# A change to a kernel

A Trainium2 kernel in raw Bass. Each change is traced through the code before it is run; then its result is given, and at the end why.

## The inputs

From the reference program:

~~~python
kernel_name = 'mk_conv_attn_hybrid_d2_conv_nchw256_r4_00a84d'
~~~

The reference program's inputs, by name, type and shape:

~~~text
x: float32 [4, 64, 16, 16]
L0_conv_Wg: float32 [32, 64]
L0_conv_bg: float32 [32]
L0_conv_Wt: float32 [32, 64]
L0_conv_bt: float32 [32]
L0_conv_Wp: float32 [32, 64]
L0_conv_bp: float32 [32]
L0_conv_Wo: float32 [64, 32]
L0_conv_bo: float32 [64]
L1_attn_W_attn: float32 [64, 192]
L1_attn_W_proj: float32 [64, 64]
L1_ffn_Wr: float32 [64, 8]
L1_ffn_br: float32 [8]
L1_ffn_W1: float32 [8, 64, 64]
L1_ffn_b1: float32 [8, 64]
L1_ffn_g1: float32 [8, 64]
L1_ffn_be1: float32 [8, 64]
L1_ffn_m1: float32 [8, 64]
L1_ffn_v1: float32 [8, 64]
L1_ffn_W2: float32 [8, 64, 64]
L1_ffn_b2: float32 [8, 64]
L1_ffn_g2: float32 [8, 64]
L1_ffn_be2: float32 [8, 64]
L1_ffn_m2: float32 [8, 64]
L1_ffn_v2: float32 [8, 64]
L1_ffn_Wo: float32 [8, 64, 64]
L1_ffn_bo: float32 [8, 64]
~~~

## The kernel

This version passes the check below. Parts that the changes do not touch are left out, as marked.

~~~python
from contextlib import ExitStack
import itertools
import numpy as np
import concourse.bass as bass
from concourse import mybir
F32 = mybir.dt.float32
F32R = mybir.dt.float32r
BF16 = mybir.dt.bfloat16
ALU = mybir.AluOpType
ACT = mybir.ActivationFunctionType
X = mybir.AxisListType.X
P = 128
MASKED = -3.0e38
EPS_LN = 1e-5
EPS_BN = 1e-3
SHAPES = dict(B=4, C=64, CI=32, E=8)
ROWS = {"conv": SHAPES["C"] + 1}
ROLE_THETA, ROLE_PHI, ROLE_Q, ROLE_K = range(4)
PACKS = {
    "conv": (("th4", 256), ("vx", 129), ("g", 65), ("woT", 64)),
    "ident": (("ident", 128), ("roles", 4), ("experts", 8)),
    "attn": (("qk", 256), ("v", 64), ("proj", 64), ("causal", 128), ("bn", 40)),
    "ffn": (("w1", 512), ("w2", 512), ("wo", 256), ("wr", 8), ("br", 8), ("bo", 128)),
}
def columns(pack):
    at, start = {}, 0
    for name, n in PACKS[pack]:
        at[name] = slice(start, start + n)
        start += n
    return at, start
def laid_out(inputs):
    w = {n: np.asarray(inputs[n]) for n in inputs}
    C, CI, E = SHAPES["C"], SHAPES["CI"], SHAPES["E"]
    packs = {}
    for pack in PACKS:
        at, n = columns(pack)
        a = np.zeros((P, n), np.float32)
        packs[pack] = a[0:ROWS.get(pack, P)], {name: a[:, at[name]] for name in at}
    B, N = w["x"].shape[0], w["x"].shape[2] * w["x"].shape[3]
# ... lines 40 to 61 left out
    for half in range(2):
# ... lines 63 to 71 left out
            v["bn"][:, c:c + 4] = w[f"L1_ffn_{n}{i + 1}"].reshape(4, P).T
            if i == 1:
                v["bn"][:, c + 1:c + 4:2] = np.roll(v["bn"][:, c + 1:c + 4:2], C, axis=0)
    v = packs["ffn"][1]
    for half in range(2):
        v["w1"][half * C:half * C + C, :] = w["L1_ffn_W1"].transpose(1, 0, 2).reshape(C, E * C)
        v["wr"][half * C:half * C + C, :] = w["L1_ffn_Wr"]
    for e in range(E):
        rows, c = (e % 2) * C, e // 2 * P + ((e + e // 2) % 2) * C
        v["w2"][rows:rows + C, c:c + C] = w["L1_ffn_W2"][e]
    wo = w["L1_ffn_Wo"].reshape(4, P, C).transpose(1, 0, 2).copy()
    wo[:, 1::2, :] = np.roll(wo[:, 1::2, :], C, axis=0)
    v["wo"][:] = wo.reshape(P, 4 * C)
    v["br"][0, :] = w["L1_ffn_br"]
    for half in range(2):
        for side in range(2):
            v["bo"][half * E:half * E + E, side * C:side * C + C] = w["L1_ffn_bo"]
    return {"x1": x1} | {f"pack_{pack}": packs[pack][0] for pack in packs}
def conv_attention_moe(nc, a):
    B, C, H, W = a["out"].shape
    N = H * W
    CI, E = SHAPES["CI"], SHAPES["E"]
    NB = N // P
    HEADS, HS = 4, C // 4
    PAIRS = E * C // P
    assert (B, C, N, CI, NB, E, PAIRS) == (4, 64, 256, 32, 2, 8, 4)
    SB = 2
    HW = 2 * HS
    CX = 2 * C + 1
    with ExitStack() as ctx:
        def sb(name, shape, dt=F32):
            return ctx.enter_context(nc.sbuf_tensor(name, shape, dt))
        def ps(name, shape):
            return ctx.enter_context(nc.psum_tensor(name, shape, F32))
        def sem(name):
            return ctx.enter_context(nc.semaphore(name))
        packs = {}
# ... lines 109 to 117 left out
        conv_g, conv_woT = packs["conv.g"][0:CI, :], packs["conv.woT"][0:CI, :]
        attn_qk, attn_v, attn_proj = packs["attn.qk"], packs["attn.v"][0:C, :], packs["attn.proj"][0:C, :]
        bn = packs["attn.bn"].rearrange("p (a v q) -> p a v q", a=2, v=5)
        w1, wr = packs["ffn.w1"], packs["ffn.wr"]
        w2 = packs["ffn.w2"].rearrange("p (q k) -> p q k", q=PAIRS)
        wo = packs["ffn.wo"].rearrange("p (q c) -> p q c", q=PAIRS)
        br, bo = packs["ffn.br"][0:1, :], packs["ffn.bo"][0:2 * E, :]
        neg_ident = sb("neg_ident", [P, P])
        minus_hi = sb("minus_hi", [P, P], F32R)
        ident_bf = sb("ident_bf", [P, P], BF16)
        causal_bf = sb("causal_bf", [P, P], BF16)
        ones_r = sb("ones_r", [P, P], F32R)
        ones_f = sb("ones_f", [P, P])
        bn_var = sb("bn_var", [P, 2, PAIRS])
        bn_rs = sb("bn_rs", [P, 2, PAIRS])
        bn_s = sb("bn_s", [P, 2, PAIRS])
        bn_d = sb("bn_d", [P, 2, PAIRS])
        bn_ds = sb("bn_ds", [P, 2, PAIRS])
        bn_c = sb("bn_c", [P, 2, PAIRS])
        wr4 = sb("wr4", [P, E])
        pair_sel = sb("pair_sel", [2 * E, E, C], F32R)
        half = sb("half", [P, 2 * PAIRS])
        warm = sb("warm", [P, 512], BF16)
        def per_batch(name, shape, dt=F32):
            return [sb(f"{name}{b}", shape, dt) for b in range(B)]
        def two(name, shape, dt=F32):
            return [sb(f"{name}{i}", shape, dt) for i in range(2)] * (B // 2)
# ... lines 145 to 155 left out
        ln = [dict(st=per_batch(f"ln{i}_st", [P, NB, 6]), mv=per_batch(f"ln{i}_mv", [P, NB, 2]),
                   var=per_batch(f"ln{i}_var", [P, NB]), rs=per_batch(f"ln{i}_rs", [P, NB]),
                   xs=per_batch(f"ln{i}_xs", [P, NB, 2, C]))
              for i in range(2)]
        xT = per_batch("xT", [P, N])
        x2T = sb("x2T", [P, B, N])
# ... lines 162 to 172 left out
        xsum = [sb(f"xsum{i}", [P, N]) for i in range(B - 2)]
# ... lines 174 to 181 left out
        h2 = sb("h2", [P, PAIRS, B * N])
        o_sb = sb("o_sb", [P, B // SB, N])
        A = ps("A", [P, 3, 512])
        PR = [ps(f"PR{i}", [P, 512]) for i in range(2)]
        Q = [ps(f"Q{i}", [P, 512]) for i in range(2)]
        M = ps("M", [P, 512])
        sums = [A[:, 2, 0:N], M[:, N:2 * N]]
# ... lines 189 to 197 left out
        filled = sem("filled")
# ... lines 199 to 211 left out
        pv2_ps, r2_ok, y2_ok, yT_ps, y_ok, pj_ps, t2_ok = map(
            sem, ("pv2_ps", "r2_ok", "y2_ok", "yT_ps", "y_ok", "pj_ps", "t2_ok"))
        rows_done = sem("rows_done")
        layer_ps, relu_ok = ([sem(f"{name}{s}") for s in range(3)] for name in ("layer_ps", "relu_ok"))
        aff_ok = [sem(f"aff_ok{s}") for s in range(2)]
        xsum_ok = sem("xsum_ok")
        g_ps, g_step, g_exp, g_ok, gT_ps, gT_ok, wb_ps, cw_ps, cw_ok = map(
            sem, ("g_ps", "g_step", "g_exp", "g_ok", "gT_ps", "gT_ok", "wb_ps", "cw_ps", "cw_ok"))
        gated, l3_ps, o_ok = map(sem, ("gated", "l3_ps", "o_ok"))
        FILL = {"loads": 10, 1: 1}
        BATCH_OF = {2.8: 3, 3: 3, 3.05: 3, 3.1: 2, 3.15: 3}
        KEYS_ON_PE = 1
        ATTN_SLOT = {4: 4, 5: 5, 5.1: 5, 5.2: 5, 5.3: 5, 5.5: 6, 5.6: 6, 6: 7, 6.1: 7, 6.2: 7, 7: 8, 7.1: 8, 8: 9, 8.1: 9, 8.15: 9, 9.9: 10, 8.2: 9,
                     8.25: 9, 9: 10, 9.1: 10, 10: 11, 10.2: 11}
        FFN_SLOT = {11.0: 13, 11.1: 13, 11.2: 14, 11.3: 15, 12.0: 16, 12.1: 16, 12.2: 16, 12.3: 16, 13.0: 16}
        FFN_PIECES = {11.0: (0, 0, 0), 11.1: (0, 0, 1), 11.2: (0, 0, 2), 11.3: (0, 0, 3),
                      12.0: (0, 1, 0), 12.1: (0, 1, 1), 12.2: (0, 1, 2), 12.3: (0, 1, 3), 13.0: (1, 0, 0)}
        FRONT_SLOTS = 7
        SLOTS = 1 + ATTN_SLOT[10] + 2 * (B - 1)
        def slot_of(step, b):
            if step in FFN_SLOT:
                return FFN_SLOT[step] if b == 0 else None
            if step in BATCH_OF:
                return FRONT_SLOTS if b == BATCH_OF[step] else None
            if step in (10, 10.2) and (b == 2) != (step == 10.2):
                return None
            if step in (8.15, 8.25, 9.9) and b < B - 1:
                return None
            return ATTN_SLOT[step] + 2 * b
        def schedule(*order):
            for slot in range(FRONT_SLOTS, SLOTS):
                for step in order:
                    for b in range(B):
                        if slot_of(step, b) == slot:
                            yield step, b
        def diagonal(engine, out, m):
            n = m.shape[1]
            return engine.tensor_tensor(out, neg_ident[:, :].unsqueeze(1).to_broadcast([P, n, P]),
                                        m.unsqueeze(2).to_broadcast([P, n, P]), ALU.mult)
        def own_columns(v2_b, start):
            return v2_b[:, :, :, start:start + HS]
        SETS = [(0, 1), (2,), (3,)]
        SCORE_BANKS = [A[:, i, :] for i in range(2)]
        LAYER_BANKS = {(0, 0): (PR, PR), (0, 1): (SCORE_BANKS, PR), (1, 0): (SCORE_BANKS, PR), (1, 1): (SCORE_BANKS, PR),
                       (2, 0): (Q, PR), (2, 1): (Q, PR)}
        AFFINE = {0: (1, 3), 1: (0, 1), 2: ()}
        def order_of(s, i, q):
            return 2 * PAIRS // 2 * (q // 2) + 2 * i + q % 2 if s == 2 else PAIRS * i + q
        def layer(s, i, q):
            return order_of(s, i, q), LAYER_BANKS[s, i][q // 2][q % 2][:, 0:len(SETS[s]) * N]
        def finished(s, i, q):
            if i and q in AFFINE[s]:
                return aff_ok[s], AFFINE[s].index(q) + 1
            if s == 2:
                return relu_ok[s], order_of(s, i, q) + 1
            return relu_ok[s], PAIRS * i + len([p for p in range(q + 1) if not (i and p in AFFINE[s])])
        def columns_of(s):
            return slice(SETS[s][0] * N, (SETS[s][-1] + 1) * N)
        block = ctx.enter_context(nc.Block())
        @block.sync
        def _(sp):
            sp.dma_start(x1[:, 0, :], a["x1"][:, 0, :]).then_inc(x_in[0], 16)
            sp.dma_start(x1[:, 1:B, :], a["x1"][:, 1:B, :]).then_inc(x_in[1], 16)
            sp.dma_start(packs["attn"][:, :], a["pack_attn"]).then_inc(attn_in, 16)
            sp.dma_start(packs["ffn"][:, :], a["pack_ffn"]).then_inc(ffn_in, 16)
            ov = a["out"].rearrange("(s t) c h w -> s (t c) (h w)", t=SB)
            for s in range(B // SB):
                sp.wait_ge(o_ok, s + 1)
                sp.dma_start(ov[s], o_sb[:, s, :]).then_inc(out_done, 16)
            sp.wait_ge(out_done, 16 * (B // SB))
        @block.gpsimd
        def _(pool):
            pool.memset(ones_f[:, :], 1.0).then_inc(filled, 1)
            pool.memset(half[:, :], -0.5).then_inc(filled, 1)
            for i in range(2):
                pool.memset(own_columns(v2[i], HS), 1.0).then_inc(filled, 1)
            def root(i, b):
                pool.wait_ge(ln[i]["s_eps"], b + 1)
                pool.tensor_tensor(ln[i]["rs"][b][:, :], ln[i]["var"][b][:, :], half[:, 0:NB],
                                   ALU.pow).then_inc(ln[i]["s_pow"], 1)
            front = ((1, 0), (1, 1), (1, 2), (3, 0), (1, 3), (3, 1), (3, 2))
            for step, b in itertools.chain(front, schedule(9, 6, 10, 10.2, 7, 3)):
                if step == 1:
                    if b == 0:
                        pool.wait_ge(v_const, 2)
                        pool.wait_ge(filled, 2)
                    pool.wait_ge(m1_ok, b + 1)
                    diagonal(pool, diag1[b][:, :, :], m1[b][:, :]).then_inc(d1_ok, 1)
                if step == 3:
                    root(0, b)
                if step == 7 and b == 0:
                    pool.wait_ge(bn_step, 1)
                    pool.tensor_tensor(bn_rs[:, :, :].rearrange("p a q -> p (a q)"),
                                       bn_var[:, :, :].rearrange("p a q -> p (a q)"), half[:, :],
                                       ALU.pow).then_inc(bn_pow, 1)
                if step == 6:
                    if b > 1:
                        pool.wait_ge(s2t_ps, 2 * (b - 1))
                    pool.wait_ge(m2_ok, NB * b + 1)
                    diagonal(pool, diag2[b][:, :, 0, :], m2[b][:, 0, :]).then_inc(d2a_ok, 1)
                if step == 9:
                    root(1, b)
                if step in (10, 10.2) and 0 < b < B - 1:
                    pool.wait_ge(ln[1]["s_TT"], b + 1)
                    if b > 1:
                        pool.wait_ge(xsum_ok, b - 1)
                    first = (x2T[:, 0, :] if b == 1 else xsum[b - 2][:, :])
                    pool.tensor_tensor(xsum[b - 1][:, :], first, x2T[:, b, :],
                                       ALU.add).then_inc(xsum_ok, 1)
        @block.scalar
        def _(act):
            act.dma_start(packs["conv"][:, :], a["pack_conv"]).then_inc(conv_in, 16)
            act.dma_start(packs["ident"][:, :], a["pack_ident"]).then_inc(ident_in, 16)
            def copy(out, in_):
                return act.activation(out, in_, ACT.Copy)
            act.wait_ge(vx_w, 1)
            copy(conv_vx[:, 0:C], Q[1][0:C + 1, 0:C]).then_inc(vxw_ok, 1)
            def relu(s, i, q):
                n, bank = layer(s, i, q)
                out = (h2 if i else h1)[:, q, columns_of(s)]
                act.wait_ge(layer_ps[s], n + 1)
                act.activation(out, bank, ACT.Relu, bias=bn_c[:, i, q:q + 1],
                               scale=bn_s[:, i, q:q + 1]).then_inc(relu_ok[s], 1)
            def xT_copy(i, b, out, bank):
                act.wait_ge(ln[i]["s_T"], b + 1)
                copy(out, bank[:, 0:N]).then_inc(ln[i]["s_TT"], 1)
            front = ((0, 0), (0.1, 0), (0, 1), (0.1, 1), (0, 2), (0.1, 2), (2, 0), (0, 3), (0.1, 3), (2, 1), (2, 2), (4, 0),
                     (2, 3), (5.1, 0), (5.2, 0), (4, 1), (5.6, 0), (5, 0))
            for step, b in itertools.chain(front, schedule(10.2, 8.2, 11.3, 5.1, 5.2, 10, 5, 11.0, 11.1, 7, 11.2, 12.0, 12.2, 4)):
                if step == 0:
                    act.wait_ge(f_ps, b + 1)
                    copy(f_tmp[b][:, :, :], Q[b % 2][:, :].rearrange("p (t n) -> p t n", t=2)).then_inc(f_rnd, 1)
                if step == 0.1:
                    act.wait_ge(vx_ps, b + 1)
                    copy(vx[b][:, :, :], PR[0][:, 0:NB * CX].rearrange("p (n c) -> p n c", n=NB)).then_inc(vx_ok, 1)
                if step == 2:
                    act.wait_ge(s1t_ps, b + 1)
                    act.activation(p1[b][:, :, :], s1t[b].rearrange("p (n i) -> p n i", n=NB),
                                   ACT.Exp).then_inc(p1_ok, 1)
                if step == 4:
                    xT_copy(0, b, xT[b][:, :], Q[1] if b else PR[1])
                if step == 5:
                    act.wait_ge(v_ps, b + 1)
                    act.wait_ge(filled, 3 + b % 2)
                    if b > 1:
                        act.wait_ge(pv2_ps, b - 1)
                    copy(own_columns(v2[b], 0), vps.rearrange("p (n h d) -> p n h d", n=NB, h=HEADS)).then_inc(v_ok, 1)
                if step == 5.1:
                    if b > 1:
                        act.wait_ge(q_ok, b - 1)
                    act.wait_ge(q_ps, b + 1)
                    copy(qk_tmp[b][:, 0, :], PR[0][:, :]).then_inc(q_rnd, 1)
                if step == 5.2:
                    if b > 1:
                        act.wait_ge(k_ok, b - 1)
                    act.wait_ge(k_ps, b + 1)
                    copy(qk_tmp[b][:, 1, :], PR[1][:, :]).then_inc(k_rnd, 1)
                if step == 5.6 and b < KEYS_ON_PE:
                    act.wait_ge(k_split, b + 1)
                    copy(k_s[b][:, :, :].rearrange("p g n -> p (g n)"), PR[1][:, :]).then_inc(k_ok, 1)
                if step == 7:
                    if b > 1:
                        act.wait_ge(pv2_ps, b - 1)
                    for i, banks in enumerate((slice(0, 1), slice(1, 3))):
                        act.wait_ge(s2t_ps, 2 * b + i + 1)
                        act.activation(p2[b][:, banks, :], A[:, banks, :], ACT.Exp, scale=float(HS) ** -0.5).then_inc(p2_ok, 1)
                if step == 8.2:
                    act.wait_ge(yT_ps, b + 1)
                    copy(yT[b][:, :], yTps).then_inc(y_ok, 1)
                if step in (10, 10.2):
                    xT_copy(1, b, x2T[:, b, :], Q[1])
                if step in FFN_PIECES:
                    act.wait_ge(bn_step, 5)
                    relu(*FFN_PIECES[step])
            relu(1, 0, 0)
            relu(1, 0, 1)
            act.wait_ge(g_step, 2)
            act.activation(ge[:, :, :], gl[:, :, :], ACT.Exp).then_inc(g_exp, 1)
            relu(1, 0, 2)
            relu(1, 0, 3)
            act.wait_ge(gT_ps, 1)
            copy(gwT[:, :], M[0:2 * E, N:2 * N]).then_inc(gT_ok, 1)
            relu(2, 0, 0)
            relu(2, 0, 1)
            relu(1, 1, 2)
            relu(1, 1, 3)
            act.wait_ge(cw_ps, 1)
            copy(cw[:, :], M[:, 0:N]).then_inc(cw_ok, 1)
            relu(2, 1, 0)
# ... lines 401 to 404 left out
            relu(2, 1, 3)
        @block.vector
        def _(v):
            def mul_add(out, in0, scalar, in1):
                return v.scalar_tensor_tensor(out=out, in0=in0, scalar=scalar, in1=in1, op0=ALU.mult, op1=ALU.add)
            v.memset(warm[:, :], 0.0).then_inc(warm_ok, 1)
            v.memset(ones_r[:, :].bitcast(F32), 1.0).then_inc(v_const, 1)
            v.wait_ge(ident_in, 16)
            v.tensor_scalar(neg_ident[:, :], ident, -1.0, None, ALU.mult).then_inc(v_const, 1)
            v.tensor_copy(ident_bf[:, :], ident).then_inc(v_const, 1)
            v.tensor_scalar(minus_hi[:, :], ident, role[ROLE_K], None, ALU.mult).then_inc(v_const, 1)
            def mask_constant():
                v.wait_ge(attn_in, 16)
                v.tensor_copy(causal_bf[:, :], packs["attn.causal"]).then_inc(v_const, 1)
            def norm_parameters(part):
                g, bb, m, var, be = (bn[:, :, j, :] for j in range(5))
                if part == 0:
                    v.wait_ge(attn_in, 16)
                    v.tensor_scalar(bn_var[:, :, :], var, EPS_BN, None, ALU.add).then_inc(bn_step, 1)
                    v.tensor_tensor(bn_d[:, :, :], bb, m, ALU.subtract).then_inc(bn_step, 1)
                    return
                v.wait_ge(bn_pow, 1)
                v.tensor_tensor(bn_s[:, :, :], g, bn_rs[:, :, :], ALU.mult).then_inc(bn_step, 1)
                v.wait_ge(bn_step, 3)
                v.tensor_tensor(bn_ds[:, :, :], bn_d[:, :, :], bn_s[:, :, :], ALU.mult).then_inc(bn_step, 1)
                v.wait_ge(bn_step, 4)
                v.tensor_tensor(bn_c[:, :, :], bn_ds[:, :, :], be, ALU.add).then_inc(bn_step, 1)
            def expert_weights():
                v.wait_ge(ffn_in, 16)
                v.tensor_copy(pair_sel[:, :, :], packs["ident.experts"][0:2 * E, :].unsqueeze(2).to_broadcast([2 * E, E, C]))\
                    .then_inc(sel_ok, 1)
                v.tensor_scalar(wr4[:, :], wr, 1.0 / B, None, ALU.mult).then_inc(wr_ok, 1)
            def layer_norm(i, b, t, ready):
                l = ln[i]
                v.wait_ge(ready, b + 1)
                for n in range(NB):
                    v.bn_stats(l["st"][b][:, n, :], t[:, n, :]).then_inc(l["s_stats"], 1)
                for n in range(NB):
                    v.wait_ge(l["s_stats"], NB * b + n + 1)
                    v.bn_aggr(l["mv"][b][:, n, :], l["st"][b][:, n, :]).then_inc(l["s_aggr"], 1)
                v.wait_ge(l["s_aggr"], NB * (b + 1))
                v.tensor_scalar(l["var"][b][:, :], l["mv"][b][:, :, 1], EPS_LN, None, ALU.add).then_inc(l["s_eps"], 1)
            def affine(s, i, q):
                n, bank = layer(s, i, q)
                v.wait_ge(layer_ps[s], n + 1)
                v.wait_ge(bn_step, 5)
                v.tensor_scalar(h2[:, q, columns_of(s)], bank, bn_s[:, i, q:q + 1], bn_c[:, i, q:q + 1], ALU.mult,
                                ALU.add).then_inc(aff_ok[s], 1)
            def normed(i, b, t):
                l = ln[i]
                v.wait_ge(l["s_pow"], b + 1)
                for n in range(NB):
                    v.tensor_scalar(l["xs"][b][:, n, :, :], t[:, n, :].unsqueeze(1).to_broadcast([P, 2, C]),
                                    l["mv"][b][:, n, 0:1], l["rs"][b][:, n:n + 1],
                                    ALU.subtract, ALU.mult).then_inc(l["s_xs"], 1)
            front = ((0, 0), (1, 0), (0, 1), (0, 2), (1, 1), (1, 2), (2, 0), (0, 3), (3, 0), (3.05, 0), (1, 3), (3.1, 0),
                     (3, 1), (3.05, 1), (3, 2), (3.1, 1), (5.1, 0), (3, 3), (3.05, 2))
            for step, b in itertools.chain(front, schedule(8.1, 6, 6.1, 6.2, 3.1, 5.1, 5.3, 3.05, 3.15, 9, 12.1, 9.1, 12.3, 8,
# ... lines 463 to 499 left out
                if step == 6:
                    v.wait_ge(s2a_ps, b + 1)
                    v.tensor_reduce(m2[b][:, 0, :], A[:, 0, :].rearrange("p (h j) -> p h j", h=HEADS), X,
                                    ALU.max).then_inc(m2_ok, 1)
                if step == 6.1:
                    v.wait_ge(s2b_ps, 2 * (b + 1))
                    v.tensor_reduce(m2[b][:, 1, :].rearrange("p (g t) -> p t g", t=2),
                                    A[:, 1:3, :].rearrange("p t (g j) -> p t g j", g=2), X,
                                    ALU.max).then_inc(m2_ok, 1)
                if step == 6.2:
                    if b > 1:
# ... lines 511 to 515 left out
                if step == 8.1:
# ... lines 517 to 519 left out
                    v.tensor_tensor(y2[b][:, :, :, :], pv2[:, :, :, 0:HS],
                                    r2[b][:, :, :].unsqueeze(3).to_broadcast([P, NB, HEADS, HS]),
                                    ALU.mult).then_inc(y2_ok, 1)
                if step == 9:
                    v.wait_ge(pj_ps, b + 1)
                    v.tensor_tensor(t2[b][:, :, :], Q[0][:, 0:NB * C].rearrange("p (n c) -> p n c", n=NB),
                                    t1[b][:, :, :], ALU.add).then_inc(t2_ok, 1)
                    layer_norm(1, b, t2[b], t2_ok)
                if step == 9.1:
# ... lines 529 to 532 left out
            logits = M[:, 0:NB * E].rearrange("p (n e) -> p n e", n=NB)
            v.tensor_reduce(gm[:, :], logits, X, ALU.max).then_inc(g_step, 1)
            v.wait_ge(g_step, 1)
            v.tensor_tensor(gl[:, :, :], logits, gm[:, :].unsqueeze(2).to_broadcast([P, NB, E]),
                            ALU.subtract).then_inc(g_step, 1)
            v.wait_ge(g_exp, 1)
            v.tensor_reduce(gs[:, :], ge[:, :, :], X, ALU.add).then_inc(g_step, 1)
            v.wait_ge(g_step, 3)
            v.reciprocal(gr[:, :], gs[:, :]).then_inc(g_step, 1)
            v.wait_ge(g_step, 4)
            v.tensor_tensor(gws[:, :, 0, :].bitcast(F32R), ge[:, :, :], gr[:, :].unsqueeze(2).to_broadcast([P, NB, E]),
                            ALU.mult).then_inc(g_step, 1)
            v.wait_ge(g_step, 5)
            for n in range(NB):
                v.scalar_tensor_tensor(out=gws[:, n, 1, :], in0=ge[:, n, :], scalar=gr[:, n:n + 1],
                                       in1=gws[:, n, 0, :], op0=ALU.mult, op1=ALU.subtract).then_inc(g_ok, 1)
            for q in AFFINE[1]:
                affine(1, 1, q)
            for s in range(B // SB):
                for q in range(PAIRS):
                    v.wait_ge(wb_ps, q // 2 + 1)
                    h = h2[:, q, SB * N * s:SB * N * (s + 1)].rearrange("p (b n) -> p b n", b=SB)
                    gate = A[:, q // 2, (q % 2) * N:(q % 2 + 1) * N].unsqueeze(1).to_broadcast([P, SB, N])
                    for expert_set in ((0,), (1, 2))[s]:
                        v.wait_ge(*finished(expert_set, 1, q))
                    if q in AFFINE[s]:
                        v.scalar_tensor_tensor(out=h, in0=h, scalar=0.0, in1=gate, op0=ALU.max, op1=ALU.mult)\
                            .then_inc(gated, 1)
                    else:
                        v.tensor_tensor(h, h, gate, ALU.mult).then_inc(gated, 1)
            v.wait_ge(cw_ok, 1)
            for s in range(B // SB):
                v.wait_ge(l3_ps, s + 1)
                v.tensor_tensor(o_sb[:, s, :], sums[s], cw[:, :], ALU.add).then_inc(o_ok, 1)
        @block.tensor
        def _(pe):
            def mm(out, lhsT, rhs, start=True, stop=True, **k):
                return pe.matmul(out, lhsT, rhs, start=start, stop=stop, **k)
            def keep_busy(step, bank):
                for _ in range(FILL[step]):
                    mm(bank, warm[:, 0:P], warm[:, 0:bank.shape[-1]])
            pe.wait_ge(warm_ok, 1)
            keep_busy("loads", M[:, :])
            pe.wait_ge(conv_in, 16)
            mm(Q[1][0:C + 1, 0:C], conv_g, conv_woT).then_inc(vx_w, 1)
            logits = [M[:, n * E:(n + 1) * E] for n in range(NB)]
            def transposed(i, b, bank):
                pe.wait_ge(ln[i]["s_xs"], NB * (b + 1))
                for n in range(NB):
                    last = pe.transpose(bank[:, n * P:(n + 1) * P],
                                        ln[i]["xs"][b][:, n, :, :].rearrange("p t c -> p (t c)"), ident)
                last.then_inc(ln[i]["s_T"], 1)
            def residual(*batches):
                pe.wait_ge(t2_ok, batches[-1] + 1)
                for n in range(NB):
                    for b in batches:
                        side = (b % SB) * C
                        mm(sums[b // SB][side:side + C, n * P:(n + 1) * P], t2[b][:, n, :], ident, start=(n == 0),
                           stop=False)
            def first_layer(s, q):
                n, bank = layer(s, 0, q)
                if s == 0 and q > 1:
                    pe.wait_ge(*finished(0, 0, q - 2))
                elif s == 1:
                    pe.wait_ge(*finished(0, 1, q))
                elif s == 2 and q > 1:
                    pe.wait_ge(*finished(1, 1, q))
                copy = slice((q % 2) * C, (q % 2) * C + C)
                mm(bank, w1[copy, q * P:(q + 1) * P],
                   x2T[copy, :, :].rearrange("p b n -> p (b n)")[:, columns_of(s)]).then_inc(layer_ps[s], 1)
            def second_layer(s, q):
                pe.wait_ge(*finished(s, 0, q + 1))
                if s == 0 and q == 0:
                    pe.wait_ge(p2_ok, 2 * B)
                for pair in (q, q + 1):
                    bank = layer(s, 1, pair)[1]
                    for e in range(2):
                        rows = slice(e * C, e * C + C)
                        to = ((e + pair) % 2) * C
                        last = mm(bank[to:to + C, :], w2[rows, pair, to:to + C], h1[rows, pair, columns_of(s)])
                    last.then_inc(layer_ps[s], 1)
            front = ((0, 0), (0.1, 0), (0, 1), (0.1, 1), (1, 0), (0, 2), (0.1, 2), (2, 0), (1, 1), (2.1, 0), (1, 2), (0, 3),
                     (0.1, 3), (2, 1), (3, 0), (1, 3), (2.1, 1), (2, 2), (2.1, 2), (3, 1), (2, 3), (3, 2), (4, 0), (2.1, 3),
                     (5.1, 0), (3, 3), (5, 0), (4, 1), (5.5, 0))
            for step, b in itertools.chain(front, schedule(8, 8.15, 10.2, 6, 8.2, 8.25, 5.1, 5, 10, 11.0, 7, 7.1, 9, 11.2,
                                                           12.0, 12.2, 9.9, 4)):
                if step == 0:
                    pe.wait_ge(x_in[min(b, 1)], 16)
                    if b == 1:
                        pe.wait_ge(vxw_ok, 1)
                    if b > 1:
                        pe.wait_ge(f_split, 2 * (b - 1))
# ... lines 625 to 644 left out
                if step == 2:
                    pe.wait_ge(f_split, 2 * (3 if b == 1 else b + 1))
                    if b > 1:
                        pe.wait_ge(p1_ok, b - 1)
# ... lines 649 to 711 left out
                def rows(s, h, cols):
                    return s[b][64 * (h % 2):64 * (h % 2) + 64, h // 2, cols]
                def scores(bank, t, g, left, right, left_cols, right_cols, start):
                    return mm(bank[:, g, :], rows(left, 2 * g + t, left_cols), rows(right, 2 * g + t, right_cols),
                              start=start, stop=False)
                def mask(out, left, right, heads, stop):
                    return mm(out, left[:, :], right[:, :].unsqueeze(1).to_broadcast([P, heads, P]), start=False,
                              stop=stop)
# ... lines 720 to 744 left out
                if step == 7:
# ... lines 746 to 749 left out
                    scores(wide[1], 1, 0, k_s, q_s, first, both, True)
                    scores(mixed[:, 0, :, :], 0, 1, k_s, q_s, second, second, False).then_inc(rows_done, 1)
                    scores(wide[1], 1, 1, k_s, q_s, first, both, False)
                    scores(wide[0], 0, 0, k_s, q_s, first, both, True)
# ... lines 754 to 760 left out
                if step == 7.1:
# ... lines 762 to 769 left out
                    mm(A[:, 2, :].rearrange("p (h i) -> p h i", h=HEADS), ones_r[:, :], diag2[b][:, :, 1, :],
                       start=False).then_inc(s2t_ps, 1)
                if step == 8:
                    if b == 0:
# ... lines 774 to 798 left out
                    pe.wait_ge(y_ok, b + 1)
                    for n in range(NB):
                        for t in range(2):
                            last = mm(Q[0][t * C:(t + 1) * C, n * C:(n + 1) * C],
                                      yT[b][:, n * P + t * C:n * P + (t + 1) * C], attn_proj)
                    last.then_inc(pj_ps, 1)
                if step in (8.15, 8.25):
                    residual(int(step == 8.25))
                if step == 9.9:
                    pe.wait_ge(xsum_ok, B - 2)
                    pe.wait_ge(wr_ok, 1)
                    pe.wait_ge(y_ok, B)
                    for n in range(NB):
                        mm(logits[n], xsum[B - 3][0:C, n * P:(n + 1) * P], wr4[0:C, :], start=(n == 0), stop=False)
                        mm(logits[n], ones_f[0:1, :], br, start=False, stop=False)
                if step in (10, 10.2):
                    pe.wait_ge(p1_ok, B)
                    pe.wait_ge(ln[0]["s_TT"], B)
                    if b > 0:
                        pe.wait_ge(ln[1]["s_TT"], b)
                    if b == B - 1:
                        pe.wait_ge(t2_ok, B)
                    transposed(1, b, Q[1])
                if step in FFN_PIECES:
                    s, i, q = FFN_PIECES[step]
                    if i == 0:
                        pe.wait_ge(q_ok, B)
                        pe.wait_ge(k_ok, B)
                        pe.wait_ge(ln[1]["s_TT"], SETS[s][-1] + 1)
                        pe.wait_ge(ffn_in, 16)
                        first_layer(s, q)
                        first_layer(s, q + 1)
                    else:
                        second_layer(s, q)
            def third_layer(s, q):
                pe.wait_ge(gated, PAIRS * s + q + 1)
                for t in range(SB):
                    b = SB * s + t
                    last = mm(sums[s][t * C:t * C + C, :], wo[:, q, :], h2[:, q, b * N:(b + 1) * N], start=False,
                              stop=(q == PAIRS - 1))
                if q == PAIRS - 1:
                    last.then_inc(l3_ps, 1)
            first_layer(1, 0)
            first_layer(1, 1)
            pe.wait_ge(ln[1]["s_TT"], B)
            for n in range(NB):
                last = mm(logits[n], x2T[0:C, B - 1, n * P:(n + 1) * P], wr4[0:C, :], start=False,
                          stop=(n == NB - 1))
            last.then_inc(g_ps, 1)
            first_layer(1, 2)
            first_layer(1, 3)
            second_layer(1, 0)
            first_layer(2, 0)
            first_layer(2, 1)
            pe.wait_ge(g_ok, NB)
            for n in range(NB):
                last = pe.transpose(M[0:2 * E, N + n * P:N + (n + 1) * P],
                                    gws[:, n, :, :].rearrange("p t e -> p (t e)"), ident)
            last.then_inc(gT_ps, 1)
            second_layer(1, 2)
            pe.wait_ge(gT_ok, 1)
            pe.wait_ge(sel_ok, 1)
            for q in AFFINE[1]:
                pe.wait_ge(*finished(1, 1, q))
            for q in range(PAIRS):
                last = mm(A[:, q // 2, (q % 2) * N:(q % 2 + 1) * N],
                          pair_sel[:, 2 * q:2 * q + 2, :].rearrange("e t c -> e (t c)"), gwT[:, :])
                if q % 2:
                    last.then_inc(wb_ps, 1)
            mm(M[:, 0:N], bo, gwT[:, :].bitcast(F32)).then_inc(cw_ps, 1)
            second_layer(2, 0)
            first_layer(2, 2)
            first_layer(2, 3)
            third_layer(0, 0)
            third_layer(0, 1)
            pe.wait_ge(cw_ok, 1)
            residual(SB, SB + 1)
            second_layer(2, 2)
            third_layer(0, 2)
            third_layer(0, 3)
            for q in range(PAIRS):
                third_layer(1, q)
def kernel(**inputs):
    import concourse.bacc as _bacc
    from concourse import mybir as _mybir
    from concourse.bass_utils import run_bass_kernel_spmd as _run
    nc = _bacc.Bacc("TRN2", target_bir_lowering=False, num_devices=1)
    arrays, args = {}, {}
    for name, v in laid_out(inputs).items():
        arrays[f"in_{name}_dram"] = v
        args[name] = nc.dram_tensor(f"in_{name}_dram", v.shape, _mybir.dt.from_np(v.dtype), kind="ExternalInput").ap()
    args["out"] = nc.dram_tensor("out_0_dram", inputs["x"].shape, _mybir.dt.float32, kind="ExternalOutput").ap()
    conv_attention_moe(nc, args)
    r = _run(nc, [arrays], core_ids=[0])
    return r.results[0]["out_0_dram"]
~~~

## The check

Each version is built for the chip and then run in the instruction-level simulator with its race detector on. The run must end, and the outputs must be finite and agree with the reference within bounds. A version can fail by a data race, a semaphore race, a deadlock, NaN or inf, wrong values, a read of memory that it has not written, or a refusal by the build. The simulator fills memory that was never written with NaN and refuses most reads of bytes that still belong to an earlier tile.

## Change 1, to the kernel above

~~~diff
--- before.py
+++ after.py
@@ -20,7 +20,7 @@
     "conv": (("th4", 256), ("vx", 129), ("g", 65), ("woT", 64)),
     "ident": (("ident", 128), ("roles", 4), ("experts", 8)),
     "attn": (("qk", 256), ("v", 64), ("proj", 64), ("causal", 128), ("bn", 40)),
-    "ffn": (("w1", 512), ("w2", 512), ("wo", 256), ("wr", 8), ("br", 8), ("bo", 128)),
+    "ffn": (("w1", 512), ("w2", 512), ("wo", 256), ("wr", 8), ("bo", 128)),
 }
 def columns(pack):
     at, start = {}, 0
@@ -75,14 +75,14 @@
     v = packs["ffn"][1]
     for half in range(2):
         v["w1"][half * C:half * C + C, :] = w["L1_ffn_W1"].transpose(1, 0, 2).reshape(C, E * C)
-        v["wr"][half * C:half * C + C, :] = w["L1_ffn_Wr"]
+    v["wr"][0:C, :] = w["L1_ffn_Wr"]
+    v["wr"][C, :] = w["L1_ffn_br"]
     for e in range(E):
         rows, c = (e % 2) * C, e // 2 * P + ((e + e // 2) % 2) * C
         v["w2"][rows:rows + C, c:c + C] = w["L1_ffn_W2"][e]
     wo = w["L1_ffn_Wo"].reshape(4, P, C).transpose(1, 0, 2).copy()
     wo[:, 1::2, :] = np.roll(wo[:, 1::2, :], C, axis=0)
     v["wo"][:] = wo.reshape(P, 4 * C)
-    v["br"][0, :] = w["L1_ffn_br"]
     for half in range(2):
         for side in range(2):
             v["bo"][half * E:half * E + E, side * C:side * C + C] = w["L1_ffn_bo"]
@@ -121,13 +121,12 @@
         w1, wr = packs["ffn.w1"], packs["ffn.wr"]
         w2 = packs["ffn.w2"].rearrange("p (q k) -> p q k", q=PAIRS)
         wo = packs["ffn.wo"].rearrange("p (q c) -> p q c", q=PAIRS)
-        br, bo = packs["ffn.br"][0:1, :], packs["ffn.bo"][0:2 * E, :]
+        bo = packs["ffn.bo"][0:2 * E, :]
         neg_ident = sb("neg_ident", [P, P])
         minus_hi = sb("minus_hi", [P, P], F32R)
         ident_bf = sb("ident_bf", [P, P], BF16)
         causal_bf = sb("causal_bf", [P, P], BF16)
         ones_r = sb("ones_r", [P, P], F32R)
-        ones_f = sb("ones_f", [P, P])
         bn_var = sb("bn_var", [P, 2, PAIRS])
         bn_rs = sb("bn_rs", [P, 2, PAIRS])
         bn_s = sb("bn_s", [P, 2, PAIRS])
@@ -223,7 +222,7 @@
         KEYS_ON_PE = 1
         ATTN_SLOT = {4: 4, 5: 5, 5.1: 5, 5.2: 5, 5.3: 5, 5.5: 6, 5.6: 6, 6: 7, 6.1: 7, 6.2: 7, 7: 8, 7.1: 8, 8: 9, 8.1: 9, 8.15: 9, 9.9: 10, 8.2: 9,
                      8.25: 9, 9: 10, 9.1: 10, 10: 11, 10.2: 11}
-        FFN_SLOT = {11.0: 13, 11.1: 13, 11.2: 14, 11.3: 15, 12.0: 16, 12.1: 16, 12.2: 16, 12.3: 16, 13.0: 16}
+        FFN_SLOT = {11.0: 13, 11.1: 13, 11.2: 14, 11.3: 15, 12.0: 15, 12.1: 16, 12.2: 16, 12.3: 16, 13.0: 16}
         FFN_PIECES = {11.0: (0, 0, 0), 11.1: (0, 0, 1), 11.2: (0, 0, 2), 11.3: (0, 0, 3),
                       12.0: (0, 1, 0), 12.1: (0, 1, 1), 12.2: (0, 1, 2), 12.3: (0, 1, 3), 13.0: (1, 0, 0)}
         FRONT_SLOTS = 7
@@ -235,7 +234,7 @@
                 return FRONT_SLOTS if b == BATCH_OF[step] else None
             if step in (10, 10.2) and (b == 2) != (step == 10.2):
                 return None
-            if step in (8.15, 8.25, 9.9) and b < B - 1:
+            if step in (8.15, 9.9) and b < B - 1:
                 return None
             return ATTN_SLOT[step] + 2 * b
         def schedule(*order):
@@ -281,7 +280,7 @@
             sp.wait_ge(out_done, 16 * (B // SB))
         @block.gpsimd
         def _(pool):
-            pool.memset(ones_f[:, :], 1.0).then_inc(filled, 1)
+            pool.memset(xsum[B - 3][C:C + 1, :], float(B)).then_inc(filled, 1)
             pool.memset(half[:, :], -0.5).then_inc(filled, 1)
             for i in range(2):
                 pool.memset(own_columns(v2[i], HS), 1.0).then_inc(filled, 1)
@@ -315,8 +314,8 @@
                     pool.wait_ge(ln[1]["s_TT"], b + 1)
                     if b > 1:
                         pool.wait_ge(xsum_ok, b - 1)
-                    first = (x2T[:, 0, :] if b == 1 else xsum[b - 2][:, :])
-                    pool.tensor_tensor(xsum[b - 1][:, :], first, x2T[:, b, :],
+                    first = (x2T[0:C, 0, :] if b == 1 else xsum[b - 2][0:C, :])
+                    pool.tensor_tensor(xsum[b - 1][0:C, :], first, x2T[0:C, b, :],
                                        ALU.add).then_inc(xsum_ok, 1)
         @block.scalar
         def _(act):
@@ -548,18 +547,24 @@
                                        in1=gws[:, n, 0, :], op0=ALU.mult, op1=ALU.subtract).then_inc(g_ok, 1)
             for q in AFFINE[1]:
                 affine(1, 1, q)
-            for s in range(B // SB):
-                for q in range(PAIRS):
-                    v.wait_ge(wb_ps, q // 2 + 1)
-                    h = h2[:, q, SB * N * s:SB * N * (s + 1)].rearrange("p (b n) -> p b n", b=SB)
-                    gate = A[:, q // 2, (q % 2) * N:(q % 2 + 1) * N].unsqueeze(1).to_broadcast([P, SB, N])
-                    for expert_set in ((0,), (1, 2))[s]:
-                        v.wait_ge(*finished(expert_set, 1, q))
-                    if q in AFFINE[s]:
-                        v.scalar_tensor_tensor(out=h, in0=h, scalar=0.0, in1=gate, op0=ALU.max, op1=ALU.mult)\
-                            .then_inc(gated, 1)
-                    else:
-                        v.tensor_tensor(h, h, gate, ALU.mult).then_inc(gated, 1)
+            def gate(q, first, last, sets):
+                v.wait_ge(wb_ps, q // 2 + 1)
+                h = h2[:, q, first * N:(last + 1) * N].rearrange("p (b n) -> p b n", n=N)
+                w = A[:, q // 2, (q % 2) * N:(q % 2 + 1) * N].unsqueeze(1).to_broadcast([P, last + 1 - first, N])
+                for expert_set in sets:
+                    v.wait_ge(*finished(expert_set, 1, q))
+                if q in AFFINE[sets[0]]:
+                    v.scalar_tensor_tensor(out=h, in0=h, scalar=0.0, in1=w, op0=ALU.max, op1=ALU.mult).then_inc(gated, 1)
+                else:
+                    v.tensor_tensor(h, h, w, ALU.mult).then_inc(gated, 1)
+            for q in range(PAIRS):
+                gate(q, 0, 1, (0,))
+            gate(0, 2, 3, (1, 2))
+            gate(1, 2, 3, (1, 2))
+            gate(2, 2, 2, (1,))
+            gate(3, 2, 2, (1,))
+            gate(2, 3, 3, (2,))
+            gate(3, 3, 3, (2,))
             v.wait_ge(cw_ok, 1)
             for s in range(B // SB):
                 v.wait_ge(l3_ps, s + 1)
@@ -600,11 +605,11 @@
                 copy = slice((q % 2) * C, (q % 2) * C + C)
                 mm(bank, w1[copy, q * P:(q + 1) * P],
                    x2T[copy, :, :].rearrange("p b n -> p (b n)")[:, columns_of(s)]).then_inc(layer_ps[s], 1)
-            def second_layer(s, q):
-                pe.wait_ge(*finished(s, 0, q + 1))
-                if s == 0 and q == 0:
+            def second_layer(s, *pairs):
+                pe.wait_ge(*finished(s, 0, pairs[-1]))
+                if (s, pairs[0]) == (0, 0):
                     pe.wait_ge(p2_ok, 2 * B)
-                for pair in (q, q + 1):
+                for pair in pairs:
                     bank = layer(s, 1, pair)[1]
                     for e in range(2):
                         rows = slice(e * C, e * C + C)
@@ -614,8 +619,8 @@
             front = ((0, 0), (0.1, 0), (0, 1), (0.1, 1), (1, 0), (0, 2), (0.1, 2), (2, 0), (1, 1), (2.1, 0), (1, 2), (0, 3),
                      (0.1, 3), (2, 1), (3, 0), (1, 3), (2.1, 1), (2, 2), (2.1, 2), (3, 1), (2, 3), (3, 2), (4, 0), (2.1, 3),
                      (5.1, 0), (3, 3), (5, 0), (4, 1), (5.5, 0))
-            for step, b in itertools.chain(front, schedule(8, 8.15, 10.2, 6, 8.2, 8.25, 5.1, 5, 10, 11.0, 7, 7.1, 9, 11.2,
-                                                           12.0, 12.2, 9.9, 4)):
+            for step, b in itertools.chain(front, schedule(8, 8.15, 10.2, 6, 8.2, 12.0, 5.1, 5, 10, 11.0, 7, 7.1, 9, 11.2,
+                                                           12.1, 12.2, 9.9, 4)):
                 if step == 0:
                     pe.wait_ge(x_in[min(b, 1)], 16)
                     if b == 1:
@@ -802,15 +807,15 @@
                             last = mm(Q[0][t * C:(t + 1) * C, n * C:(n + 1) * C],
                                       yT[b][:, n * P + t * C:n * P + (t + 1) * C], attn_proj)
                     last.then_inc(pj_ps, 1)
-                if step in (8.15, 8.25):
-                    residual(int(step == 8.25))
+                if step == 8.15:
+                    residual(0, 1)
                 if step == 9.9:
+                    pe.wait_ge(filled, 1)
                     pe.wait_ge(xsum_ok, B - 2)
                     pe.wait_ge(wr_ok, 1)
                     pe.wait_ge(y_ok, B)
                     for n in range(NB):
-                        mm(logits[n], xsum[B - 3][0:C, n * P:(n + 1) * P], wr4[0:C, :], start=(n == 0), stop=False)
-                        mm(logits[n], ones_f[0:1, :], br, start=False, stop=False)
+                        mm(logits[n], xsum[B - 3][0:C + 1, n * P:(n + 1) * P], wr4[0:C + 1, :], start=(n == 0), stop=False)
                 if step in (10, 10.2):
                     pe.wait_ge(p1_ok, B)
                     pe.wait_ge(ln[0]["s_TT"], B)
@@ -829,14 +834,14 @@
                         first_layer(s, q)
                         first_layer(s, q + 1)
                     else:
-                        second_layer(s, q)
-            def third_layer(s, q):
-                pe.wait_ge(gated, PAIRS * s + q + 1)
-                for t in range(SB):
-                    b = SB * s + t
-                    last = mm(sums[s][t * C:t * C + C, :], wo[:, q, :], h2[:, q, b * N:(b + 1) * N], start=False,
+                        second_layer(s, *((q, q + 1) if q == 2 else (q,)))
+            def third_layer(n, q, *batches):
+                pe.wait_ge(gated, n)
+                for b in batches:
+                    side = (b % SB) * C
+                    last = mm(sums[b // SB][side:side + C, :], wo[:, q, :], h2[:, q, b * N:(b + 1) * N], start=False,
                               stop=(q == PAIRS - 1))
-                if q == PAIRS - 1:
+                if q == PAIRS - 1 and b % SB:
                     last.then_inc(l3_ps, 1)
             first_layer(1, 0)
             first_layer(1, 1)
@@ -847,7 +852,7 @@
             last.then_inc(g_ps, 1)
             first_layer(1, 2)
             first_layer(1, 3)
-            second_layer(1, 0)
+            second_layer(1, 0, 1)
             first_layer(2, 0)
             first_layer(2, 1)
             pe.wait_ge(g_ok, NB)
@@ -855,7 +860,7 @@
                 last = pe.transpose(M[0:2 * E, N + n * P:N + (n + 1) * P],
                                     gws[:, n, :, :].rearrange("p t e -> p (t e)"), ident)
             last.then_inc(gT_ps, 1)
-            second_layer(1, 2)
+            second_layer(1, 2, 3)
             pe.wait_ge(gT_ok, 1)
             pe.wait_ge(sel_ok, 1)
             for q in AFFINE[1]:
@@ -866,18 +871,22 @@
                 if q % 2:
                     last.then_inc(wb_ps, 1)
             mm(M[:, 0:N], bo, gwT[:, :].bitcast(F32)).then_inc(cw_ps, 1)
-            second_layer(2, 0)
+            second_layer(2, 0, 1)
             first_layer(2, 2)
             first_layer(2, 3)
-            third_layer(0, 0)
-            third_layer(0, 1)
+            third_layer(1, 0, 0, 1)
+            third_layer(2, 1, 0, 1)
             pe.wait_ge(cw_ok, 1)
             residual(SB, SB + 1)
-            second_layer(2, 2)
-            third_layer(0, 2)
-            third_layer(0, 3)
-            for q in range(PAIRS):
-                third_layer(1, q)
+            second_layer(2, 2, 3)
+            third_layer(3, 2, 0, 1)
+            third_layer(4, 3, 0, 1)
+            third_layer(5, 0, 2, 3)
+            third_layer(6, 1, 2, 3)
+            third_layer(7, 2, 2)
+            third_layer(8, 3, 2)
+            third_layer(9, 2, 3)
+            third_layer(10, 3, 3)
 def kernel(**inputs):
     import concourse.bacc as _bacc
     from concourse import mybir as _mybir
~~~

### Trace

1. Hunks in diff order.
- `PACKS["ffn"]` drops `br`; `bo` moves 8 columns left.
- `laid_out`: `wr` rows 0..63 = Wr, row 64 = br; the `br` fill goes.
- The names `br` and `ones_f` go.
- `FFN_SLOT[12.0]` 16 to 15, a table shared by all queues.
- `slot_of`: 8.25 leaves the last-batch filter.
- Pool: the first memset writes `xsum[1][64:65, :]` = 4.0, `filled` +1.
- Pool adds narrowed to partitions 0..63.
- Vector gating becomes ten `gate` calls, `gated` 1..10.
- `second_layer(s, *pairs)`; it waits on `finished(s, 0, pairs[-1])`.
- PE schedule: 8.25 out, 12.0 after 8.2, 12.1 in.
- 8.15 runs `residual(0, 1)` into `sums[0]` = `A[:, 2, 0:256]`.
- 9.9 waits on `filled` 1; one matmul per n, K = 65.
- `third_layer(n, q, *batches)` and the tail calls.

2. Bias folding. `wr4 = wr * 1/B`, so row 64 holds br/4. `xsum[1]` row 64 is 4.0, giving br once. The tail logits matmul reads `wr4[0:C, :]` only, so br is not added twice. The pack starts as `np.zeros`, so rows 65..127 are defined. The memset starts at partition 64 with one partition, in SBUF, legal for Pool. The adds write `xsum[b - 1][0:C, :]`, disjoint from row 64. Part of `laid_out` is left out; the printed hunks cover `wr`, `br` and `bo`.

3. Does `pe.wait_ge(filled, 1)` order the memset? It is Pool's first increment, and the number of `filled` increments stays four, so `pool.wait_ge(filled, 2)` and `act.wait_ge(filled, 3 + b % 2)` keep their meaning. The Trainium skill, GPSIMD Engine Reference, states that a Pool instruction completes when all eight cores are done and that each core is FIFO, so value 1 belongs to this memset. PE also waits on `xsum_ok` 2, raised by later Pool instructions. Row 64 is written before it is read.

4. Logits bits in M. n = 0 has `start=True` and clears the bank's bits; n = 1 overwrites columns 8..15; the tail matmuls add. One group per column range, correct.

5. Slots after the change. `SLOTS` = 1 + 11 + 6 = 18. For b = 3: step 6 at 13, steps 7 and 7.1 at 14, steps 8, 8.15, 8.2 at 15, steps 9, 9.9 at 16, step 10 at 17. 10.2 (b = 2) is at 15.
PE slot 15: 8(3), 8.15(3), 10.2(2), 8.2(3), 12.0. Slot 16: 9(3), 12.1, 12.2, 9.9.
ACT order is 10.2, 8.2, 11.3, ..., 12.0, 12.2. Slot 13: 8.2(2), 10(1), 11.0, 11.1. Slot 14: 7(3), 11.2. Slot 15: 10.2(2), 8.2(3), 11.3, 12.0. Slot 16: 12.2.

6. Do `relu_ok[0]` counts hold? ACT issues relu (0,0,0..3) as 1..4, (0,1,0) as 5, (0,1,2) as 6. `finished(0,1,0)` = 4 + 1 = 5; `finished(0,1,2)` = 4 + len([0, 2]) = 6. `layer_ps[0]` increments run n = 0..3, then pair 0, pair 1, pairs 2 and 3 as 5..8, matching `order_of`. The counts agree.

7. Can PE 12.0 in slot 15 deadlock? It waits on `relu_ok[0]` 1 (ACT slot 13) and `p2_ok` 8 (ACT 7(3), slot 14). Both precede it and need only PE work of slots up to 14. ACT 12.0 waits on `layer_ps[0]` 5, which PE 12.0 gives. PE slot 16 12.1 needs `relu_ok[0]` 2; 12.2 needs 4, from ACT 11.3 in slot 15, which needs PE 11.2 of slot 14. Vector keeps 12.1 and 12.3 in slot 16 after its step 9, and PE 9(3) precedes PE 12.1. No cycle forms.

8. Narrower h1 waits. Pair 0 reads `h1[rows, 0, columns_of(0)]`, written by relu (0,0,0), value 1. Pair 1 reads q = 1, value 2. Each read has its own wait. Pairs 2 and 3 wait for 4 and write PR[0], PR[1], whose readers relu (0,0,2), (0,0,3) are 3 and 4.

9. Bank A0 for pair 0 and A1 for pair 1: who read them last? ACT step 7(3), `p2_ok` 7 and 8, covered by `pe.wait_ge(p2_ok, 2 * B)`, which blocks the PE queue ahead of pair 1 too. Vector's reads at 6(3) and 6.1(3) yield `m2[3]`, from which `diag2` feeds 7.1(3) and so `s2t_ps`, ahead of ACT 7(3). PE 8(3), 8.2(3): bodies partly left out, and `yTps` is defined in unseen lines. The Trainium skill, TensorE page, states that matmuls start and end in program order, so earlier PE writes land first. While ACT reads A0 in relu (0,1,0), PE writes Q[0], A1, PR, M and Q[1], all other banks.

10. `residual(0, 1)` at 8.15. It waits on `t2_ok` 2, raised by Vector 9(1) in slot 12, well before slot 15. Bank A2 was already written at 8.15 by `residual(0)` after 8(3), so the first write into A2 keeps its position; only batch 1's writes move up from 8.25. Order: n = 0, b = 0 on partitions 0..63 with start; n = 0, b = 1 on 64..127 with start; then n = 1 without. The Trainium skill, PSUM page, states that the clear covers the bank only on the quadrants written, so b = 1's start leaves b = 0's bits set, and the n = 1 writes overwrite cleared columns 128..255. No later start touches A2: `wb` and the layers use A0 and A1.

11. Gates. 1..4: q = 0..3, batches 0, 1, set 0; q in (1, 3) takes the max form as before. 5, 6: batches 2, 3, q = 0, 1 in `AFFINE[1]`, max form; the max on batch 3's relu output changes nothing. Waits: `aff_ok[1]` 1, 2 and `relu_ok[2]` 3, 4. Gate 7, 8: batch 2, `finished(1,1,2)` = 4 + 1 = 5, `finished(1,1,3)` = 6, against ACT's order (1,0,0..3), (1,1,2), (1,1,3). Gate 9, 10: batch 3, `order_of(2,1,2)` = 6, so 7 and 8. Broadcast to `[P, 1, N]` is a plain view. One PSUM input and one SBUF input each. The ten in-place regions are disjoint.

12. `third_layer` against the gates: (1,q0), (2,q1), (3,q2), (4,q3) for batches 0, 1; (5,q0), (6,q1) for 2, 3; (7,q2,b2), (8,q3,b2), (9,q2,b3), (10,q3,b3). Each n matches the gate that wrote that `h2` slice. `l3_ps`: call 4 ends with b = 1, increment 1; call 8 has b = 2, `b % SB` = 0, none; call 10 has b = 3, increment 2. Two increments against `v.wait_ge(l3_ps, s + 1)`. In-order matmul completion puts call 8 before call 10. `stop` falls on the last matmul of each partition half.

13. Tail deadlock? Gates 9, 10 need `relu_ok[2]` 7, 8, which need `second_layer(2, 2, 3)`, issued before `third_layer(3, ...)`; it waits on `finished(2,0,3)` = 6. Vector reads `sums[0]` only after gate 10, as it did after gate 8; A2 is complete at `l3_ps` 1, and PE then writes only M. `residual(2, 3)` stays behind `cw_ok`, after ACT's read of M.

14. No fault was found. Space only shrinks. The riskiest new access is PE's write to A0 in slot 15, closed by `pe.wait_ge(p2_ok, 2 * B)`; next is the K = 65 read of `xsum[1]`, closed by `pe.wait_ge(filled, 1)`. Remaining doubt lies in the left-out bodies of PE steps 8 and 9 and Vector's schedule list. The forecast is a pass.

Verdict before the run: it passes the check (chance of passing: 80 in 100).

### Result

The version failed with a data race.

~~~text
RaceCondition: Serialization hazard (Pool instruction with Q7 core 0 writing SBUF partitions 64-79 then Pool instruction with Q7 core 4 writing SBUF partitions 64-79): the earlier instruction is Pool instruction #5 and engine Pool is only synchronized with Pool instructions through #4 when the current instruction issues; two Q7 cores both reading, or both writing, the same 16 SBUF partitions at the same time can corrupt data and hang the Pool engine (seen on trn2 hardware). Make the Pool engine wait for the earlier instruction's completion before it issues the current one.
Earlier instruction:
I-63 :  PL Memset out=[dt.float32@xsum1_set+16384:[[256, 1], [1, 256]]] mode=Const constant=1082130432  update:S[filled]++1
Current instruction:
I-64 :  PL Memset out=[dt.float32@half_set:[[8, 128], [1, 8]]] mode=Const constant=3204448256  update:S[filled]++1
~~~

## Trying a fix

The message names two Pool memsets. I-63, Pool instruction #5, fills `xsum[B - 3][C:C + 1, :]`: offset 16384 is 64 rows of 256, and 1082130432 is 4.0. Cores are counted from the operand's start partition, so core 0 writes partition 64. I-64 fills `half[:, :]` from partition 0, so core 4 writes partitions 64-79. Pool is synchronized only through #4, and queue order orders each core with itself, not core 0 with core 4. The new `xsum` memset set this off; `ones_f` started at partition 0. Pool must wait for `filled` 1 before issuing the next instruction. That also covers the `v2` fills and everything later. Moving the memset would only meet other Pool neighbours. The narrowed `xsum` adds start at partition 0 and keep the usual cores.

~~~diff
--- before.py
+++ after.py
@@ -282,4 +282,5 @@
         def _(pool):
             pool.memset(xsum[B - 3][C:C + 1, :], float(B)).then_inc(filled, 1)
+            pool.wait_ge(filled, 1)
             pool.memset(half[:, :], -0.5).then_inc(filled, 1)
             for i in range(2):
~~~

The wait counts the memset's own completion, so core 0 is done with partition 64 before core 4 can reach it. No increment is added, and the four `filled` counts keep their meaning. The wait cannot deadlock, since its increment needs nothing from another engine. The remaining Pool operands printed start at partition 0. The risk is a second fault hidden behind this early stop, in the moved layer pieces, the split gates or a left-out line. Chance of passing: 85 in 100.

The patched version passed the check.

The pass confirms that the wait after the row-64 fill removes the reported pair; the patched version was not run on a chip. This cures the fault and gives up only the overlap of that fill with the Pool instructions after it. "Moving the memset would only meet other Pool neighbours" holds only within the Pool queue: a fill on the vector queue, with its own semaphore for PE and the printed waits on `filled` lowered by one, should also mend it. Without the lower counts `act.wait_ge(filled, 3 + b % 2)` would wait for a fourth increment that never comes.

## Why change 1 failed

Two Q7 cores must not both write, or both read, one group of 16 partitions at once, even in different tensors. The message states this as seen on trn2. The Trainium skill, GPSIMD Engine Reference, agrees that consecutive Pool instructions are no barrier between cores. Before the change `ones_f[:, :]` and `half[:, :]` both covered 128 partitions from partition 0, so each group kept one core.

The trace in hindsight. Step 2 stopped short: "The memset starts at partition 64 with one partition, in SBUF, legal for Pool." That holds for the operand alone. Step 3 then ordered the memset only against PE's read through `filled`. No step set it against its Pool neighbour, the `half` memset.

The printed code shows a full-width memset replaced by one starting at partition 64, followed directly by a 128-partition memset with no `wait_ge`. The skill's warning about unsynchronised cores was reason to ask which core serves it.

Step 3's per-core order is sound: the GPSIMD page says that a core starts the next instruction once it finishes its share of the last, and the word FIFO for these cores is the TensorE page's. That order holds within one core and says nothing of two cores on one partition group. Step 14's "No fault was found" is the verdict that the run refutes, and its list of risky accesses leaves this pair out. The counts of steps 6 and 12 hold, and the patched version keeps them. The trace named no second fault, and the run of the patched version showed none.

To carry over. When a change adds, moves or reshapes a Pool compute instruction, or drops a wait between two of them, compare the start partitions of their operands. Where the starts differ, check whether two different cores both write, or both read, the same 16-partition group, in any tensor, and look for a completion wait between the two instructions. They need not be adjacent in the queue.
